# A change to a kernel

A Trainium2 kernel in raw Bass. Each change is traced through the code before it is run; then its result is given, and at the end why.

## The inputs

From the reference program:

~~~python
kernel_name = 'mk_macaron_d2_jaxref_r8_16af80'
~~~

The reference program's inputs, by name, type and shape:

~~~text
L0_attn_x: float32 [4, 1024, 128]
L0_attn_Wqkv: float32 [384, 128]
L0_attn_Wout: float32 [128, 128]
L0_attn_bout: float32 [128]
L0_ffn_router_w: float32 [8, 128]
L0_ffn_expert_bias: float32 [8]
L0_ffn_w1: float32 [8, 256, 128]
L0_ffn_w3: float32 [8, 256, 128]
L0_ffn_w2: float32 [8, 128, 256]
L0_ffn_sw1: float32 [2, 256, 128]
L0_ffn_sw3: float32 [2, 256, 128]
L0_ffn_sw2: float32 [2, 128, 256]
L1_attn_in_proj_weight: float32 [3072, 128]
L1_attn_in_proj_bias: float32 [3072]
L1_attn_out_proj_weight: float32 [128, 1024]
L1_attn_out_proj_bias: float32 [128]
L1_ffn_w_gate: float32 [352, 128]
L1_ffn_w_up: float32 [352, 128]
L1_ffn_w_down: float32 [128, 352]
~~~

## The kernel

This version passes the check below. Parts that the changes do not touch are left out, as marked.

~~~python
import concourse.bass as bass
from concourse import mybir
from contextlib import ExitStack
F32 = mybir.dt.float32
F32R = mybir.dt.float32r
ALU = mybir.AluOpType
ACT = mybir.ActivationFunctionType
AX = mybir.AxisListType
P = 128
D = 128
NT = 32
QT = 4
W = QT * P
NW = NT // QT
EPS = 1e-5
SEQ1, PER = 4, 16
class Scope:
    def __init__(self, nc, name):
        self.nc, self.name, self.stack, self.sems = nc, name, ExitStack(), []
# ... lines 20 to 22 left out
    def __exit__(self, *e):
        if self.sems:
            with self.nc.Block() as block:
                @block.gpsimd
                def _(pool):
                    for sem in self.sems:
                        pool.sem_clear(sem)
        return self.stack.__exit__(*e)
    def sb(self, name, shape, dt=F32):
        return self.stack.enter_context(self.nc.sbuf_tensor(f"{self.name}_{name}", shape, dt))
    def ps(self, name, shape, dt=F32):
        return self.stack.enter_context(self.nc.psum_tensor(f"{self.name}_{name}", shape, dt))
    def sem(self, name):
        self.sems.append(self.stack.enter_context(self.nc.semaphore(f"{self.name}_{name}")))
        return self.sems[-1]
def need(engine, sem, n):
    if not isinstance(n, int) or n > 0:
        engine.wait_ge(sem, n)
def peeled(engine, n, body):
    body(0)
    with engine.Fori(1, n) as k:
# ... lines 44 to 53 stand in the diff
    last.then_inc(step_sem, 1)
    n += 1
    dve.wait_ge(step_sem, n)
    mvv = mv[:, :].rearrange("p (t c) -> p t c", c=2)
    nc.vector.tensor_scalar(tmp[:, 0:NT], mvv[:, :, 1], EPS, None, ALU.add).then_inc(rstd_sem, 1)
    dve.wait_ge(act_sem, 1)
    nc.vector.reciprocal(rstd[:, :], std[:, :]).then_inc(step_sem, 1)
    n += 1
    dve.wait_ge(step_sem, n)
    nc.vector.tensor_tensor(tmp[:, NT:2 * NT], rstd[:, :], rstd[:, :], ALU.mult).then_inc(step_sem, 1)
    n += 1
    dve.wait_ge(step_sem, n)
    nc.vector.tensor_tensor(tmp[:, NT:2 * NT], tmp[:, NT:2 * NT], tmp[:, 0:NT], ALU.mult).then_inc(step_sem, 1)
    n += 1
    dve.wait_ge(step_sem, n)
    nc.vector.tensor_scalar(tmp[:, NT:2 * NT], tmp[:, NT:2 * NT], -0.5, 1.5, ALU.mult, ALU.add).then_inc(step_sem, 1)
    n += 1
    dve.wait_ge(step_sem, n)
    nc.vector.tensor_tensor(rstd[:, :], rstd[:, :], tmp[:, NT:2 * NT], ALU.mult).then_inc(step_sem, 1)
# ... lines 73 to 79 stand in the diff
        std, rstd, tmp = s.sb("std", [P, NT]), s.sb("rstd", [P, NT]), s.sb("tmp", [P, 2 * NT])
        xn = [s.sb(f"xn{u}", [P, W]) for u in range(2)]
        xt = [s.sb(f"xt{u}", [P, W]) for u in range(2)]
        tp = [s.ps(f"tp{u}", [P, 512]) for u in range(2)]
        lg = s.ps("lg", [P, 512])
        var_ready, std_ready, step = s.sem("var_ready"), s.sem("std_ready"), s.sem("step")
        xn_ready, xt_in_psum, high_ready, low_ready, routed = (
            s.sem(x) for x in ("xn_ready", "xt_in_psum", "high_ready", "low_ready", "routed"))
        copied = s.sem("copied")
        def columns(t, w):
            if not natural:
                return t[:, bass.ds(w * W, W)]
            return t[:, :].rearrange("p (s w n b) -> p w s n b", s=SEQ1, w=NW, b=PER)[:, bass.ds(w, 1), :, :, :]
        def source(t):
            if not natural:
                return t[:, 0:W]
            return t[:, :].rearrange("p (w n s b) -> p w s n b", w=1, s=SEQ1, b=PER)
        with nc.Block() as block:
# ... lines 98 to 136 stand in the diff
                    if router:
                        for u in range(2):
                            w = 2 * k + u
                            pe.wait_ge(copied, w + 1)
                            for j in range(QT):
                                nc.tensor.matmul(lg[:, bass.ds((w * QT + j) * 8, 8)], xt[u][:, j * P:(j + 1) * P], router[0][:, :],
                                                 start=True, stop=True).then_inc(routed, 1)
                peeled(pe, NW // 2, tiles)
        if router:
            with nc.Block() as block:
                @block.vector
                def _(dve):
                    nc.vector.tensor_copy(router[1][:, :], lg[:, 0:NT * 8])
E_ROUTED, E_SHARED, HID = 8, 2, 256
# ... lines 151 to 193 stand in the diff
            one1, one2, comb = r.sb("one1", [P, NT, 8]), r.sb("one2", [P, NT, 8]), r.sb("comb", [P, NT * 8])
            m1, m2, r1, dif, ex, den, g1, g2 = (r.sb(n, [P, NT]) for n in ("m1", "m2", "r1", "dif", "ex", "den", "g1", "g2"))
            tp = r.ps("tp", [P, 512])
            step, gap_ready, exp_ready, comb_ready, comb_transposed = (
                r.sem(x) for x in ("step", "gap_ready", "exp_ready", "comb_ready", "comb_transposed"))
            comb_kept, sent = r.sem("comb_kept"), r.sem("sent")
            wide = lambda t: t[:, :].unsqueeze(2).to_broadcast([P, NT, 8])
            rankv = rank[:, :].unsqueeze(1).to_broadcast([P, NT, 8])
            with nc.Block() as block:
                @block.vector
                def _(dve):
# ... lines 205 to 210 left out
                    done(v.tensor_tensor(L[:, :, :], logits[:, :].rearrange("p (t e) -> p t e", e=8),
                                         Wt["rb"][:, :].unsqueeze(1).to_broadcast([P, NT, 8]), ALU.add))
# ... lines 213 to 222 left out
                    v.tensor_tensor(dif[:, :], m2[:, :], m1[:, :], ALU.subtract).then_inc(gap_ready, 1)
# ... lines 224 to 229 left out
                    v.tensor_tensor(comb[:, :].rearrange("p (t e) -> p t e", e=8), one1[:, :, :], one2[:, :, :],
                                    ALU.add).then_inc(comb_ready, 1)
                    dve.wait_ge(comb_transposed, 2)
                    for i in range(2):
                        v.tensor_copy(combT[i][:, :], tp[:, i * P:(i + 1) * P]).then_inc(comb_kept, 1)
                @block.scalar
                def _(act):
                    act.wait_ge(gap_ready, 1)
                    nc.scalar.activation(ex[:, :], dif[:, :], ACT.Exp).then_inc(exp_ready, 1)
                @block.tensor
                def _(pe):
                    pe.wait_ge(comb_ready, 1)
                    for i in range(2):
                        nc.tensor.transpose(tp[:, i * P:(i + 1) * P], comb[:, i * P:(i + 1) * P], ident[:, :]).then_inc(comb_transposed, 1)
                @block.sync
                def _(sp):
                    sp.wait_ge(comb_kept, 2)
                    for i in range(2):
                        sp.dma_start(C["comb_dram"][i * P:(i + 1) * P, :], combT[i][:, :]).then_inc(sent, 16)
                    sp.wait_ge(sent, 32)
# ... lines 250 to 258 left out
        row_ready = [s.sem(f"row_ready{u}") for u in range(2)]
        cb_ready, gate_ready, up_ready, silu_ready, scaled, h_ready = (
            s.sem(x) for x in ("cb_ready", "gate_ready", "up_ready", "silu_ready", "scaled", "h_ready"))
# ... lines 262 to 265 left out
            def _(sp):
                def rows(k):
                    for u in range(2):
                        need(sp, cb_ready, 2 * k)
                        sp.dma_start(row[u][:, :].rearrange("a (r c) -> a r c", c=P),
                                     C["comb_dram"][bass.ds((2 * k + u) * QT * 8, QT * 8), :].unsqueeze(0)).then_inc(row_ready[u], 16)
                peeled(sp, NW // 2, rows)
            @block.gpsimd
            def _(pool):
                for w in range(NW):
                    pool.wait_ge(row_ready[w % 2], 16 * (w // 2 + 1))
                    if w >= 2:
                        pool.wait_ge(h_ready, NCH * (w - 2) + 2 * E_ROUTED)
                    nc.gpsimd.partition_broadcast(cb[w % 2][:, :], row[w % 2][:, :], P).then_inc(cb_ready, 1)
# ... lines 280 to 308 left out
                        last = nc.tensor.matmul(o[:, :], Wt["w2"][:, i * D:(i + 1) * D], h[i % 2][:, :],
                                                start=(i == 0), stop=(i == NCH - 1)).then_inc(h_used, 1)
# ... lines 311 to 367 left out
class Steps:
    def __init__(self, engine, sem, base=0):
        self.engine, self.sem, self.base, self.n = engine, sem, base, 0
# ... lines 371 to 379 left out
BLK = 16
# ... lines 381 to 384 left out
class Quantised:
    def __init__(self, engine, sem, base, src, y, m, am, sc, rs, used=None):
        self.st = Steps(engine, sem, base)
        self.src, self.y, self.m = (t[:, :, :] for t in (src, y, m))
        self.am, self.sc, self.rs = am[:, :], sc[:, :], rs[:, :]
        self.used = used
# ... lines 391 to 396 left out
        s.st.count(v.tensor_reduce(s.am, s.src, AX.X, ALU.max, apply_absolute_value=True))
# ... lines 398 to 420 left out
def load_fp4_weights(nc, C, s):
    d, ident = C["dram"], C["ident"]
    wgT, wuT, wdT = s.sb("wgT", [P, INNER]), s.sb("wuT", [P, INNER]), s.sb("wdT", [P, 3 * D])
    NB = (2 * 3 * P + INNER) // BLK
    with Scope(nc, s.name + "_fload") as t:
        raw, y, m = t.sb("raw", [P, NB * BLK]), t.sb("y", [P, NB, BLK]), t.sb("m", [P, NB, BLK])
        am, sc, rs = t.sb("am", [P, NB]), t.sb("sc", [P, NB]), t.sb("rs", [P, NB])
        tp = [t.ps(f"tp{i}", [P, 512]) for i in range(3)]
        loaded, zeroed, step, qstep, quantised, turned = (t.sem(x) for x in ("loaded", "zeroed", "step", "qstep", "quantised", "turned"))
        with nc.Block() as block:
            @block.sync
            def _(sp):
                sp.wait_ge(zeroed, 1)
                for i, n in enumerate(("w_gate", "w_up")):
                    for c, (a, k) in enumerate(IC):
                        o = (3 * i + c) * P
                        sp.dma_start(raw[0:k, o:o + P], d[n][a:a + k, :]).then_inc(loaded, 16)
                sp.dma_start(raw[:, 6 * P:], d["w_down"]).then_inc(loaded, 16)
# ... lines 439 to 453 left out
            def _(pe):
                pe.wait_ge(quantised, 1)
                for i in range(2):
                    for c, (a, k) in enumerate(IC):
                        o = (3 * i + c) * P
                        nc.tensor.transpose(tp[i][:, a:a + k], raw[0:k, o:o + P], ident[0:k, 0:k])
                for c, (a, k) in enumerate(IC):
                    if k < P:
                        a = INNER - P
                    last = nc.tensor.transpose(tp[2][:, c * D:(c + 1) * D], raw[:, 6 * P + a:6 * P + a + P], ident[:, :])
                last.then_inc(turned, 1)
    return dict(wgT=wgT, wuT=wuT, wdT=wdT)
TP2 = 2
NP2 = NT // TP2
XB, HB = TP2 * D // BLK, TP2 * INNER // BLK
LAG = 2
def fp4_stage(nc, C, name, Wt):
    X, ident = C["X"], C["ident"]
    with Scope(nc, name) as s:
        stats, mv = s.sb("stats", [P, NT * 6]), s.sb("mv", [P, NT * 2])
        std, rstd, tmp, shift = s.sb("std", [P, NT]), s.sb("rstd", [P, NT]), s.sb("tmp", [P, 2 * NT]), s.sb("shift", [P, NT])
        xn, xy, xm, xq = (s.sb(n, [P, XB, BLK]) for n in ("xn", "xy", "xm", "xq"))
# ... lines 476 to 481 left out
        var_ready, std_ready, stat_step, shift_ready, xn_ready, xq_ready = (
# ... lines 483 to 487 left out
        with nc.Block() as block:
# ... lines 489 to 549 left out
            def _(act):
# ... lines 551 to 554 left out
                def normalise(k, first):
                    if not first:
                        need(act, xstep, QSTEPS * (k - 1) + SRC_READ)
                    for j in range(TP2):
                        t = k * TP2 + j
                        a.activation(xn[:, :, :].rearrange("p n b -> p (n b)")[:, j * D:(j + 1) * D], X[:, bass.ds(t * D, D)],
                                     ACT.Identity, bias=shift[:, bass.ds(t, 1)], scale=rstd[:, bass.ds(t, 1)]).then_inc(xn_ready, 1)
# ... lines 562 to 594 left out
            def _(pe):
# ... lines 596 to 618 left out
                def down(k):
                    pe.wait_ge(hT_ready, k + 1)
                    need(pe, x_updated, k)
                    for j in range(TP2):
                        for c in range(3):
                            last = nc.tensor.matmul(op[:, j * D:(j + 1) * D], hT[:, (3 * j + c) * P:(3 * j + c + 1) * P],
                                                    Wt["wdT"][:, c * D:(c + 1) * D], start=(c == 0), stop=(c == 2))
# ... lines 626 to 632 left out
                        gate_up(k + 1)
                    if down_too:
                        down(k - 1)
                turn_x(0)
                gate_up(0)
                step(0, True, False)
                with pe.Fori(1, NP2 - 1) as k:
                    step(k, True, True)
                step(NP2 - 1, False, True)
                step(NP2, False, True)
# ... lines 643 to 694 stand in the diff
        qb = [s.sb(f"qb{u}", [P, W]) for u in range(2)]
        kz = [s.sb(f"kz{u}", [P, 2, W]) for u in range(2)]
        md = s.sb("md", [P, 4 * 2 * SEQ1, PER])
        Cc, Dc, Ec, Pn = (s.sb(n, [P, QT * HEADS1, SEQ1]) for n in ("Cc", "Dc", "Ec", "Pn"))
        mx, sm, ri = (s.sb(n, [P, QT * HEADS1]) for n in ("mx", "sm", "ri"))
        xsh, xsl = s.sb("xsh", [P, W], F32R), s.sb("xsl", [P, W], F32R)
        vb = [s.sb(f"vb{u}", [P, W]) for u in range(2)]
        pm = [s.sb(f"pm{u}", [P, 8, 2, SEQ1, PER]) for u in range(2)]
        pt = [s.sb(f"pt{u}", [P, 8 * P]) for u in range(2)]
        ab = s.sb("ab", [P, 4 * P])
        pq, pk, pS, pV, pA, pO = (s.ps(n, [P, 512]) for n in ("pq", "pk", "pS", "pV", "pA", "pO"))
        pT = s.ps("pT", [P, 1024])
        q_ready, k_ready, q_kept, k_kept, s_ready, masked, reduced = (
            s.sem(x) for x in ("q_ready", "k_ready", "q_kept", "k_kept", "s_ready", "masked", "reduced"))
        v_ready, v_kept, x_copied, expanded, t_ready, t_kept, pv_ready, a_kept, o_done, o_added = (
            s.sem(x) for x in ("v_ready", "v_kept", "x_copied", "expanded", "t_ready", "t_kept", "pv_ready", "a_kept", "o_done", "o_added"))
        zeroed, soft, shifted, exp_done, p_ready, bias_added = (
            s.sem(x) for x in ("zeroed", "soft", "shifted", "exp_done", "p_ready", "bias_added"))
# ... lines 713 to 722 left out
        with nc.Block() as block:
            @block.tensor
            def _(pe):
# ... lines 726 to 731 left out
                def slot(w, r, on):
                    i = 8 * w + r
                    if on(L_QK):
# ... lines 735 to 737 left out
                        split3(pq[:, :], slice(r * P, (r + 1) * P), xh[:, xs], xl[:, xs], False).then_inc(q_ready, 1)
                        need(pe, k_kept, 2 * j)
                        split3(pk[:, :], slice(INNER1 + r * P, INNER1 + (r + 1) * P), xh[:, xs], xl[:, xs], False).then_inc(k_ready, 1)
# ... lines 741 to 817 left out
            def _(dve):
                v = nc.vector
                flat = lambda t: t[:, :, :]
                def slot(w, r, on):
# ... lines 822 to 827 left out
                            v.tensor_scalar(kz[r % 2][o, par, :], pk[o, :], Wt["bqk"][o, CH1 + r:CH1 + r + 1], None, ALU.add).then_inc(k_kept, 1)
# ... lines 829 to 833 left out
                    if on(L_S):
# ... lines 835 to 838 left out
                        v.tensor_tensor(md[:, :, :], pS[:, :].rearrange("p (n b) -> p n b", b=PER),
                                        mask16[:, :].unsqueeze(1).to_broadcast([P, 32, PER]), ALU.mult).then_inc(masked, 1)
                    if on(L_OUT) and (r - L_OUT) % 2 == 1:
# ... lines 842 to 844 left out
                        v.tensor_tensor(xs, pO[:, 0:D], xs, ALU.add).then_inc(o_added, 1)
                    if on(L_S):
# ... lines 847 to 849 left out
                        v.tensor_reduce(Cc[:, :, :].rearrange("p (g h) t -> p g (h t)", g=QT)[:, :, rr * 8:rr * 8 + 8],
                                        md[:, :, :].rearrange("p (g m) b -> p g m b", g=QT), AX.X, ALU.add).then_inc(reduced, 1)
                    if r == 0 and on(1):
# ... lines 853 to 858 left out
                        v.tensor_tensor(Dc[:, :, :], Cc[:, :, :], b(mx), ALU.subtract).then_inc(shifted, 1)
                    if r == 1 and on(2):
# ... lines 861 to 867 left out
                        v.tensor_tensor(Pn[:, :, :], Ec[:, :, :], b(ri), ALU.mult).then_inc(p_ready, 1)
                for u in range(2):
                    v.memset(kz[u][:, :, :], 0.0).then_inc(zeroed, 1)
                xs = X[:, :].rearrange("p (t f) -> p t f", f=D)
                v.tensor_tensor(xs, xs, Wt["bo"][:, :].unsqueeze(1).to_broadcast([P, NT, D]), ALU.add).then_inc(bias_added, 1)
                dve.wait_ge(zeroed, 2)
# ... lines 874 to 876 left out
            def _(pool):
                g = nc.gpsimd
                LE = L_TURN - 1
                def slot(w, r, on):
                    i = 8 * w + r
                    if on(LE):
# ... lines 883 to 888 left out
                        src = Pn[:, gp * HEADS1 + 8 * u:gp * HEADS1 + 8 * u + 8, :].rearrange("p h t -> p (h t)")
                        for gg in range(2):
                            g.tensor_tensor(pm[rr % 2][:, :, gg, :, :].rearrange("p h t b -> p h t b"),
                                            src.rearrange("p (h t) -> p h t", t=SEQ1).unsqueeze(3).to_broadcast([P, 8, SEQ1, PER]),
                                            mask2[:, gg * PER:(gg + 1) * PER].unsqueeze(1).unsqueeze(1).to_broadcast([P, 8, SEQ1, PER]),
                                            ALU.mult).then_inc(expanded, 1)
                    if r == 1 and on(9):
                        need(pool, v_ready, 8 * (w - 1))
                        for dst, src in ((xsh, xh), (xsl, xl)):
                            g.tensor_copy(dst[:, :], src[:, bass.ds((w - 1) * W, W)].bitcast(F32)).then_inc(x_copied, 1)
                slots(pool, slot)
HEADS0, DH0 = 16, 8
SEQ0, BATCH0 = 1024, 4
# ... lines 902 to 947 stand in the diff
        aT = s.sb("aT", [P, NT * P])
        with Scope(nc, name + "v") as t:
            xs = [[t.sb(f"xs{u}{n}", [P, W], F32R) for n in "hl"] for u in range(2)]
            pv = [t.ps(f"pv{u}", [P, 512]) for u in range(2)]
            ones_set, bias_added, x_copied, v_ready, v_kept = (t.sem(x) for x in ("ones_set", "bias_added", "x_copied", "v_ready", "v_kept"))
            with nc.Block() as block:
                @block.vector
                def _(dve):
                    nc.vector.memset(V[:, :, :, :], 1.0).then_inc(ones_set, 1)
                    xt = X[:, :].rearrange("p (t f) -> p t f", f=D)
                    nc.vector.tensor_tensor(xt, xt, Wt["bo"][:, :].unsqueeze(1).to_broadcast([P, NT, D]), ALU.add)
                    dve.wait_ge(ones_set, 1)
                    with dve.Fori(0, NW // 2) as k:
                        for u in range(2):
                            dve.wait_ge(v_ready, 2 * k + u + 1)
                            nc.vector.tensor_copy(
                                V[:, bass.ds((2 * k + u) * QT, QT), :, 0:DH0],
                                pv[u][:, :].rearrange("p (t h d) -> p t h d", t=QT, h=HEADS0)).then_inc(v_kept, 1)
                def copies(e, copy, n):
                    def pair(k):
                        for u in range(2):
                            need(e, v_ready, 2 * k)
                            copy(xs[u][n][:, :], (xh, xl)[n][:, bass.ds((2 * k + u) * W, W)].bitcast(F32)).then_inc(x_copied, 1)
                    peeled(e, NW // 2, pair)
                @block.scalar
                def _(act):
                    copies(act, lambda o, i: nc.scalar.activation(o, i, ACT.Copy), 0)
                @block.gpsimd
                def _(pool):
                    copies(pool, nc.gpsimd.tensor_copy, 1)
                @block.tensor
                def _(pe):
                    def pair(k):
                        for u in range(2):
                            pe.wait_ge(x_copied, 4 * k + 4)
                            need(pe, v_kept, 2 * k)
                            for j in range(QT):
                                c = slice(j * P, (j + 1) * P)
                                for xx, w, a, b in ((0, "wvh", True, False), (1, "wvh", False, False), (0, "wvl", False, True)):
                                    last = nc.tensor.matmul(pv[u][:, c], xs[u][xx][:, c], Wt[w][:, :], start=a, stop=b)
                            last.then_inc(v_ready, 1)
                    peeled(pe, NW // 2, pair)
# ... lines 990 to 997 left out
        v_copied, y_added = s.sem("v_copied"), s.sem("y_added")
# ... lines 999 to 1002 left out
        ready, q_proj, k_proj, q_high, k_high, q_split, k_split, k_masked = (
            s.sem(x) for x in ("ready", "q_proj", "k_proj", "q_high", "k_high", "q_split", "k_split", "k_masked"))
        sm_ready, maxed, mstep, m_wide, m_turned, m_kept, st_ready, exp_done, pv_done = (
            s.sem(x) for x in ("sm_ready", "maxed", "mstep", "m_wide", "m_turned", "m_kept", "st_ready", "exp_done", "pv_done"))
        o_kept, o_turned, rec_done, o_normed, fin_turned, fin_kept, y_ready = (
            s.sem(x) for x in ("o_kept", "o_turned", "rec_done", "o_normed", "fin_turned", "fin_kept", "y_ready"))
# ... lines 1009 to 1035 left out
        with nc.Block() as block:
            @block.tensor
            def _(pe):
# ... lines 1039 to 1110 left out
                def values(G, kt, g, sv):
                    need(pe, exp_done, NE * G + 4 * kt + 4)
                    if kt == 0:
                        need(pe, o_kept, G)
                    lo = kt * P
                    for a, z in ([(lo, 512), (512, SEQ0)] if lo < 512 else [(lo, SEQ0)]):
                        for h in range(4):
                            last = mm(pO[32 * h:32 * h + DH0 + 1, a:z], vcur[:, kt, 4 * g + h, :],
                                      Pr[kt % 2][:, h, a:z], start=(kt == 0), stop=(kt == (3 if z == 512 else 7)))
                    last.then_inc(pv_done, 1)
# ... lines 1121 to 1211 left out
            def _(dve):
# ... lines 1213 to 1267 left out
                def epilogue():
                    output(NG - 1, G0 - 1)
                    for w in range(NW):
                        need(dve, y_ready, w + 1)
                        xs = X[:, w * W:(w + 1) * W]
                        v.tensor_tensor(xs, pM[w % 2][:, :], xs, ALU.add).then_inc(y_added, 1)
                v.memset(parts[:, :, :, :], -BIG).then_inc(ready, 1)
                v.memset(pO[:, :], 0.0).then_inc(ready, 1)
                v.memset(mw[:, :, :], 0.0).then_inc(ready, 1)
                dve.wait_ge(ready, 4)
                groups(dve, prologue, boundary, main, epilogue)
            @block.gpsimd
            def _(pool):
                g_ = nc.gpsimd
                def main(sv, g):
                    G = 4 * sv + g
                    if g == 0:
                        need(pool, pv_done, KT * G)
                        g_.tensor_copy(vcur[:, :, :, :].rearrange("p k h c -> p (k h c)"),
                                       V[:, bass.ds(sv * KT, KT), :, :].rearrange("p k h c -> p (k h c)")).then_inc(v_copied, 1)
                g_.memset(K4[96:P, :].bitcast(F32), 1.0).then_inc(ready, 1)
                pool.wait_ge(ready, 4)
                groups(pool, lambda: None, lambda sv, g: None, main, lambda: None)
def build(nc, d, out):
    with Scope(nc, "k") as s:
        BF16 = mybir.dt.bfloat16
        X = s.sb("X", [P, NT * D])
        C = dict(X=X, ident=s.sb("ident", [P, P]), rank=s.sb("rank", [P, E_ROUTED]),
# ... lines 1296 to 1298 left out
        C["comb_dram"] = nc.dram_tensor("comb_scratch", [NT * E_ROUTED, P], F32).ap()
        with Scope(nc, "c") as t:
            masks = t.sb("masks", [P, 2, P])
            loaded = t.sem("loaded")
            with nc.Block() as block:
                @block.sync
                def _(sp):
                    for dst, src in ((X[:, :], "x"), (C["ident"][:, :], "c_ident"), (C["rank"][:, :], "c_rank"),
                                     (masks[:, 0, :], "c_after_query"), (masks[:, 1, :], "c_after_key"),
                                     (C["headmask"][:, :], "c_headmask"), (C["mask16"][:, :], "c_mask16"),
                                     (C["mask2"][:, :], "c_mask2")):
                        sp.dma_start(dst, d[src]).then_inc(loaded, 16)
                @block.vector
                def _(dve):
                    dve.wait_ge(loaded, 8 * 16)
                    nc.vector.tensor_copy(C["identb"][:, :], C["ident"][:, :])
                    nc.vector.tensor_copy(C["after_query"][:, :], masks[:, 0, :])
                    nc.vector.tensor_copy(C["after_key"][:, :], masks[:, 1, :])
        def with_parts(name, run):
# ... lines 1318 to 1330 stand in the diff
            with nc.Block() as block:
                @block.sync
                def _(sp):
                    sp.dma_start(out, X[:, :]).then_inc(stored, 16)
                    sp.wait_ge(stored, 16)
def kernel(**inputs):
    import numpy as np
    import concourse.bacc as bacc
    from concourse.bass_utils import run_bass_kernel_spmd
# ... lines 1340 to 1342 left out
    down = lambda w: c(w.reshape(-1, D, HID // P, P).transpose(3, 0, 2, 1).reshape(P, -1))
# ... lines 1344 to 1348 left out
        for quad in range(3):
            headmask[32 * quad + 8 * h:32 * quad + 8 * h + 8, h] = 1.0
        headmask[[96 + h, 100 + h], h] = -1.0
    after = np.where(p[None] > p[:, None], NEG, 0.0).astype(np.float32)
# ... lines 1353 to 1374 left out
~~~

## The check

Each version is built for the chip and then run in the instruction-level simulator with its race detector on. The run must end, and the outputs must be finite and agree with the reference within bounds. A version can fail by a data race, a semaphore race, a deadlock, NaN or inf, wrong values, a read of memory that it has not written, or a refusal by the build. The simulator fills memory that was never written with NaN and refuses most reads of bytes that still belong to an earlier tile. The race detector takes semaphore waits and drains, with what follows from them, as order. Queue order serves between TensorE's matmuls and transposes, except in the row-tile case below; on another engine it does not order a compute instruction's write after an earlier compute instruction's read, whatever the distance. It also counts as data races, when nothing orders them, two engines on one PSUM bank and 32-partition quadrant, reads included; two matmuls from different row tiles of one tiling mode into one bank and quadrant; and two Pool instructions in which different Q7 cores both read or both write the same 16 partitions, the cores being counted from each operand's start partition. A wait on an engine's compute instruction covers its earlier compute instructions. Most reads of SBUF or PSUM bytes last written under another tensor's name are refused, padding included.

## Change 1, to the kernel above

~~~diff
--- before.py
+++ after.py
@@ -44,10 +44,10 @@
         body(k)
 def emit_norm_statistics(nc, dve, act_sem, rstd_sem, step_sem, steps, X, stats, mv, std, rstd, tmp):
     n = steps
-    with dve.Fori(0, NT // 4) as k:
-        for j in range(4):
-            nc.vector.bn_stats(stats[:, bass.ds((4 * k + j) * 6, 6)], X[:, bass.ds((4 * k + j) * D, D)]).then_inc(step_sem, 1)
-    n += NT
+    for t in range(NT):
+        last = nc.vector.bn_stats(stats[:, t * 6:t * 6 + 6], X[:, t * D:(t + 1) * D])
+    last.then_inc(step_sem, 1)
+    n += 1
     dve.wait_ge(step_sem, n)
     for k in range(NT):
         last = nc.vector.bn_aggr(mv[:, 2 * k:2 * k + 2], stats[:, 6 * k:6 * k + 6])
@@ -73,7 +73,20 @@
     n += 1
     dve.wait_ge(step_sem, n)
     return n
-def norm_transposed(nc, C, name, natural=False, router=None):
+class Loading:
+    def begin(self, t):
+        pass
+    def sync(self, sp):
+        pass
+    def scalar(self, act):
+        pass
+    def pool(self, pool):
+        pass
+    def tensor(self, pe):
+        pass
+    def vector(self, dve):
+        pass
+def norm_transposed(nc, C, name, load, natural=False, router=None):
     X, ident, xh, xl = C["X"], C["ident"], C["xh"], C["xl"]
     with Scope(nc, name) as s:
         stats, mv = s.sb("stats", [P, NT * 6]), s.sb("mv", [P, NT * 2])
@@ -98,39 +111,54 @@
             @block.vector
             def _(dve):
                 n = emit_norm_statistics(nc, dve, std_ready, var_ready, step, 0, X, stats, mv, std, rstd, tmp)
-                def tiles(k):
+                def normalise(w, u):
+                    need(dve, xt_in_psum, QT * (w - 1))
+                    for j in range(QT):
+                        t = w * QT + j
+                        nc.vector.tensor_scalar(xn[u][:, j * P:(j + 1) * P], X[:, bass.ds(t * D, D)],
+                                                mv[:, bass.ds(2 * t, 1)], rstd[:, bass.ds(t, 1)],
+                                                ALU.subtract, ALU.mult).then_inc(xn_ready, 1)
+                def rest(w, u):
+                    dve.wait_ge(high_ready, w + 1)
+                    nc.vector.tensor_tensor(columns(xl, w), source(tp[u]), columns(xh, w).bitcast(F32), ALU.subtract).then_inc(low_ready, 1)
+                for u in range(2):
+                    normalise(u, u)
+                with dve.Fori(0, NW // 2 - 1) as k:
                     for u in range(2):
-                        w = 2 * k + u
-                        need(dve, xt_in_psum, QT * 2 * k)
-                        for j in range(QT):
-                            t = w * QT + j
-                            nc.vector.tensor_scalar(xn[u][:, j * P:(j + 1) * P], X[:, bass.ds(t * D, D)],
-                                                    mv[:, bass.ds(2 * t, 1)], rstd[:, bass.ds(t, 1)],
-                                                    ALU.subtract, ALU.mult).then_inc(xn_ready, 1)
-                    for u in range(2):
-                        w = 2 * k + u
-                        dve.wait_ge(high_ready, w + 1)
-                        nc.vector.tensor_tensor(columns(xl, w), source(tp[u]), columns(xh, w).bitcast(F32), ALU.subtract).then_inc(low_ready, 1)
-                peeled(dve, NW // 2, tiles)
+                        rest(2 * k + u, u)
+                        normalise(2 * k + 2 + u, u)
+                for u in range(2):
+                    rest(NW - 2 + u, u)
+                load.vector(dve)
+            @block.sync
+            def _(sp):
+                load.sync(sp)
+            @block.gpsimd
+            def _(pool):
+                load.pool(pool)
             @block.scalar
             def _(act):
+                load.scalar(act)
                 act.wait_ge(var_ready, 1)
                 nc.scalar.activation(std[:, :], tmp[:, 0:NT], ACT.Sqrt).then_inc(std_ready, 1)
                 def tiles(k):
                     for u in range(2):
                         w = 2 * k + u
                         act.wait_ge(xt_in_psum, QT * (w + 1))
+                        nc.scalar.activation(columns(xh, w), source(tp[u]), ACT.Copy).then_inc(high_ready, 1)
                         if router:
-                            need(act, routed, QT * 2 * k)
+                            need(act, routed, QT * (w - 1))
                             nc.scalar.activation(xt[u][:, :], tp[u][:, 0:W], ACT.Copy).then_inc(copied, 1)
-                        nc.scalar.activation(columns(xh, w), source(tp[u]), ACT.Copy).then_inc(high_ready, 1)
                 peeled(act, NW // 2, tiles)
             @block.tensor
             def _(pe):
+                load.tensor(pe)
                 def tiles(k):
                     for u in range(2):
                         w = 2 * k + u
-                        need(pe, low_ready, 2 * k)
+                        need(pe, low_ready, w - 1)
+                        if router:
+                            need(pe, copied, w - 1)
                         for j in range(QT):
                             pe.wait_ge(xn_ready, QT * w + j + 1)
                             nc.tensor.transpose(tp[u][:, j * P:(j + 1) * P], xn[u][:, j * P:(j + 1) * P], ident[:, :]).then_inc(xt_in_psum, 1)
@@ -151,43 +179,46 @@
 E_ALL = E_ROUTED + E_SHARED
 NCH = E_ALL * HID // P
 BIG = 3.0e38
-def load_moe_weights(nc, C, s):
-    d = C["dram"]
-    w1h, w1l, w3h, w3l = (s.sb(n, [P, E_ALL * HID], F32R) for n in ("w1h", "w1l", "w3h", "w3l"))
-    w2 = s.sb("w2", [P, NCH * D])
-    rw, rb = s.sb("rw", [P, E_ROUTED]), s.sb("rb", [P, E_ROUTED])
-    with Scope(nc, s.name + "_load") as t:
-        raw = [t.sb(f"raw{i}", [P, E_ALL * HID]) for i in range(2)]
-        loaded = [t.sem("w1_loaded"), t.sem("w3_loaded")]
-        w2_loaded, high_done = t.sem("w2_loaded"), t.sem("high_done")
-        nr = E_ROUTED * HID
-        with nc.Block() as block:
-            @block.sync
-            def _(sp):
-                for i, (a, b) in enumerate((("w1", "sw1"), ("w3", "sw3"))):
-                    sp.dma_start(raw[i][:, 0:nr], d[a]).then_inc(loaded[i], 16)
-                    sp.dma_start(raw[i][:, nr:], d[b]).then_inc(loaded[i], 16)
-                sp.dma_start(w2[:, 0:E_ROUTED * 2 * D], d["w2"]).then_inc(w2_loaded, 16)
-                sp.dma_start(w2[:, E_ROUTED * 2 * D:], d["sw2"]).then_inc(w2_loaded, 16)
-                sp.dma_start(rw[:, :], d["router_w"]).then_inc(w2_loaded, 16)
-                sp.dma_start(rb[:, :], d["router_b"].to_broadcast([P, E_ROUTED])).then_inc(w2_loaded, 16)
-                sp.wait_ge(w2_loaded, 64)
-            @block.scalar
-            def _(act):
-                for i, h in enumerate((w1h, w3h)):
-                    act.wait_ge(loaded[i], 32)
-                    nc.scalar.activation(h[:, :], raw[i][:, :], ACT.Copy).then_inc(high_done, 1)
-            @block.vector
-            def _(dve):
-                for i, (h, l) in enumerate(((w1h, w1l), (w3h, w3l))):
-                    dve.wait_ge(high_done, i + 1)
-                    nc.vector.tensor_tensor(l[:, :], raw[i][:, :], h[:, :].bitcast(F32), ALU.subtract)
-    return dict(w1h=w1h, w1l=w1l, w3h=w3h, w3l=w3l, w2=w2, rw=rw, rb=rb)
-def moe_stage(nc, C, name, Wt):
+class MoeWeights(Loading):
+    def __init__(self, nc, C, s):
+        self.nc, self.d = nc, C["dram"]
+        self.w1h, self.w1l, self.w3h, self.w3l = (s.sb(n, [P, E_ALL * HID], F32R) for n in ("w1h", "w1l", "w3h", "w3l"))
+        self.w2 = s.sb("w2", [P, NCH * D])
+        self.rw, self.rb = s.sb("rw", [P, E_ROUTED]), s.sb("rb", [P, E_ROUTED])
+    def begin(self, t):
+        self.raw = [t.sb(f"raw{i}", [P, E_ALL * HID]) for i in range(2)]
+        self.loaded = [t.sem("w1_loaded"), t.sem("w3_loaded")]
+        self.router_loaded, self.w2_loaded, self.high_done = t.sem("router_loaded"), t.sem("w2_loaded"), t.sem("high_done")
+    def sync(self, sp):
+        d, nr = self.d, E_ROUTED * HID
+        for i, (a, b) in enumerate((("w1", "sw1"), ("w3", "sw3"))):
+            sp.dma_start(self.raw[i][:, 0:nr], d[a]).then_inc(self.loaded[i], 16)
+            sp.dma_start(self.raw[i][:, nr:], d[b]).then_inc(self.loaded[i], 16)
+        sp.dma_start(self.rw[:, :], d["router_w"]).then_inc(self.router_loaded, 16)
+        sp.dma_start(self.rb[:, :], d["router_b"].to_broadcast([P, E_ROUTED])).then_inc(self.router_loaded, 16)
+        sp.dma_start(self.w2[:, 0:E_ROUTED * 2 * D], d["w2"]).then_inc(self.w2_loaded, 16)
+        sp.dma_start(self.w2[:, E_ROUTED * 2 * D:], d["sw2"]).then_inc(self.w2_loaded, 16)
+        sp.wait_ge(self.w2_loaded, 32)
+    def scalar(self, act):
+        for i, h in enumerate((self.w1h, self.w3h)):
+            act.wait_ge(self.loaded[i], 32)
+            self.nc.scalar.activation(h[:, :], self.raw[i][:, :], ACT.Copy).then_inc(self.high_done, 1)
+    def pool(self, pool):
+        for i, (h, l) in enumerate(((self.w1h, self.w1l), (self.w3h, self.w3l))):
+            pool.wait_ge(self.high_done, i + 1)
+            self.nc.gpsimd.tensor_tensor(l[:, :], self.raw[i][:, :], h[:, :].bitcast(F32), ALU.subtract)
+    def tensor(self, pe):
+        pe.wait_ge(self.router_loaded, 32)
+    def ready(self):
+        return dict(w1h=self.w1h, w1l=self.w1l, w3h=self.w3h, w3l=self.w3l, w2=self.w2, rw=self.rw, rb=self.rb)
+def moe_stage(nc, C, name, load):
     X, ident, xh, xl, rank = C["X"], C["ident"], C["xh"], C["xl"], C["rank"]
     with Scope(nc, name) as s:
         logits = s.sb("logits", [P, NT * 8])
-        norm_transposed(nc, C, name + "n", router=(Wt["rw"], logits))
+        with Scope(nc, name + "_load") as t:
+            load.begin(t)
+            norm_transposed(nc, C, name + "n", load, router=(load.rw, logits))
+        Wt = load.ready()
         combT = [s.sb(f"combT{i}", [P, P]) for i in range(2)]
         with Scope(nc, name + "_route") as r:
             L, eq, L2 = r.sb("L", [P, NT, 8]), r.sb("eq", [P, NT, 8]), r.sb("L2", [P, NT, 8])
@@ -643,52 +674,48 @@
 HEADS1, DH1 = 16, 64
 INNER1 = HEADS1 * DH1
 CH1 = INNER1 // P
-def load_attention1_weights(nc, C, s):
-    d = C["dram"]
-    wh, wl = s.sb("wh", [P, 3 * INNER1], F32R), s.sb("wl", [P, 3 * INNER1], F32R)
-    wo, bqk, bv = s.sb("wo", [P, CH1 * D]), s.sb("bqk", [P, 2 * CH1]), s.sb("bv", [P, CH1])
-    bo = s.sb("bo", [P, D])
-    with Scope(nc, s.name + "_aload") as t:
-        raw = t.sb("raw", [P, 3 * INNER1])
-        bvw, ones = t.sb("bvw", [P, CH1 * P]), t.sb("ones", [P, P])
-        pb = t.ps("pb", [P, 512])
-        loaded, small_loaded, high_done, ones_ready, spread, bias_ready = (
-            t.sem(x) for x in ("loaded", "small_loaded", "high_done", "ones_ready", "spread", "bias_ready"))
-        with nc.Block() as block:
-            @block.sync
-            def _(sp):
-                sp.dma_start(raw[:, :], d["in_w"]).then_inc(loaded, 16)
-                sp.dma_start(wo[:, :], d["out_w"]).then_inc(small_loaded, 16)
-                sp.dma_start(bqk[:, :], d["in_b"][:, 0:2 * CH1]).then_inc(small_loaded, 16)
-                sp.dma_start(bv[:, :], d["in_b"][:, 2 * CH1:3 * CH1]).then_inc(small_loaded, 16)
-                sp.dma_start(bo[:, :], d["out_b"].to_broadcast([P, D])).then_inc(small_loaded, 16)
-            @block.scalar
-            def _(act):
-                act.wait_ge(loaded, 16)
-                nc.scalar.activation(wh[:, :], raw[:, :], ACT.Copy).then_inc(high_done, 1)
-            @block.vector
-            def _(dve):
-                nc.vector.memset(ones[:, :], 1.0).then_inc(ones_ready, 1)
-                dve.wait_ge(ones_ready, 1)
-                dve.wait_ge(small_loaded, 64)
-                for c in range(CH1):
-                    last = nc.vector.tensor_scalar(bvw[:, c * P:(c + 1) * P], ones[:, :], bv[:, c:c + 1], None, ALU.mult)
-                last.then_inc(spread, 1)
-                dve.wait_ge(high_done, 1)
-                nc.vector.tensor_tensor(wl[:, :], raw[:, :], wh[:, :].bitcast(F32), ALU.subtract)
-                dve.wait_ge(bias_ready, 1)
-                nc.vector.tensor_tensor(bo[:, :], bo[:, :], pb[:, 0:D], ALU.add)
-            @block.tensor
-            def _(pe):
-                pe.wait_ge(spread, 1)
-                for c in range(CH1):
-                    last = nc.tensor.matmul(pb[:, 0:D], bvw[:, c * P:(c + 1) * P], wo[:, c * D:(c + 1) * D],
-                                            start=(c == 0), stop=(c == CH1 - 1))
-                last.then_inc(bias_ready, 1)
-    return dict(wh=wh, wl=wl, wo=wo, bqk=bqk, bo=bo)
-def attention1_stage(nc, C, name, Wt):
+class Attention1Weights(Loading):
+    def __init__(self, nc, C, s):
+        self.nc, self.d = nc, C["dram"]
+        self.wh, self.wl = s.sb("wh", [P, 3 * INNER1], F32R), s.sb("wl", [P, 3 * INNER1], F32R)
+        self.wo, self.bqk, self.bo = s.sb("wo", [P, CH1 * D]), s.sb("bqk", [P, 2 * CH1]), s.sb("bo", [P, D])
+    def begin(self, t):
+        self.raw, self.bv, self.bvw = t.sb("raw", [P, 3 * INNER1]), t.sb("bv", [P, CH1]), t.sb("bvw", [P, CH1, P])
+        self.pb = t.ps("pb", [P, 512])
+        self.loaded, self.small_loaded, self.high_done, self.spread, self.bias_ready = (
+            t.sem(x) for x in ("loaded", "small_loaded", "high_done", "spread", "bias_ready"))
+    def sync(self, sp):
+        d = self.d
+        sp.dma_start(self.raw[:, :], d["in_w"]).then_inc(self.loaded, 16)
+        sp.dma_start(self.wo[:, :], d["out_w"]).then_inc(self.small_loaded, 16)
+        sp.dma_start(self.bqk[:, :], d["in_b"][:, 0:2 * CH1]).then_inc(self.small_loaded, 16)
+        sp.dma_start(self.bv[:, :], d["in_b"][:, 2 * CH1:3 * CH1]).then_inc(self.small_loaded, 16)
+        sp.dma_start(self.bo[:, :], d["out_b"].to_broadcast([P, D])).then_inc(self.small_loaded, 16)
+    def scalar(self, act):
+        act.wait_ge(self.loaded, 16)
+        self.nc.scalar.activation(self.wh[:, :], self.raw[:, :], ACT.Copy).then_inc(self.high_done, 1)
+    def pool(self, pool):
+        pool.wait_ge(self.small_loaded, 64)
+        self.nc.gpsimd.tensor_copy(self.bvw[:, :, :], self.bv[:, :].unsqueeze(2).to_broadcast([P, CH1, P])).then_inc(self.spread, 1)
+        pool.wait_ge(self.high_done, 1)
+        self.nc.gpsimd.tensor_tensor(self.wl[:, :], self.raw[:, :], self.wh[:, :].bitcast(F32), ALU.subtract)
+    def tensor(self, pe):
+        pe.wait_ge(self.spread, 1)
+        for c in range(CH1):
+            last = self.nc.tensor.matmul(self.pb[:, 0:D], self.bvw[:, c, :], self.wo[:, c * D:(c + 1) * D],
+                                         start=(c == 0), stop=(c == CH1 - 1))
+        last.then_inc(self.bias_ready, 1)
+    def vector(self, dve):
+        dve.wait_ge(self.bias_ready, 1)
+        self.nc.vector.tensor_tensor(self.bo[:, :], self.bo[:, :], self.pb[:, 0:D], ALU.add)
+    def ready(self):
+        return dict(wh=self.wh, wl=self.wl, wo=self.wo, bqk=self.bqk, bo=self.bo)
+def attention1_stage(nc, C, name, load):
     X, ident, xh, xl, mask16, mask2 = C["X"], C["ident"], C["xh"], C["xl"], C["mask16"], C["mask2"]
-    norm_transposed(nc, C, name + "n")
+    with Scope(nc, name + "_load") as t:
+        load.begin(t)
+        norm_transposed(nc, C, name + "n", load)
+    Wt = load.ready()
     NU = CH1 * NW
     L_QK, L_S, L_TURN, L_V, L_PV, L_OUT = 0, 1, 10, 10, 11, 12
     with Scope(nc, name) as s:
@@ -902,46 +929,47 @@
 G0 = HEADS0 // 4
 KT = SEQ0 // P
 NEG = -1.0e30
-def load_attention0_weights(nc, C, s):
-    d = C["dram"]
-    qk = {n: s.sb(n, [P, G0, 4, 32], F32R) for n in ("wqh", "wql", "wkh", "wkl")}
-    wvh, wvl = s.sb("wvh", [P, D], F32R), s.sb("wvl", [P, D], F32R)
-    wo, bo = s.sb("wo", [P, D]), s.sb("bo", [P, D])
-    with Scope(nc, s.name + "_zload") as t:
-        raw, high, low = t.sb("raw", [P, 3 * D]), t.sb("high", [P, 3 * D], F32R), t.sb("low", [P, 3 * D], F32R)
-        loaded, zeroed, high_done, low_done = (t.sem(x) for x in ("loaded", "zeroed", "high_done", "low_done"))
-        with nc.Block() as block:
-            @block.sync
-            def _(sp):
-                sp.dma_start(raw[:, :], d["qkv_w"]).then_inc(loaded, 16)
-                sp.dma_start(wo[:, :], d["wout"]).then_inc(loaded, 16)
-                sp.dma_start(bo[:, :], d["bout"].to_broadcast([P, D])).then_inc(loaded, 16)
-                sp.wait_ge(loaded, 48)
-            @block.vector
-            def _(dve):
-                v = nc.vector
-                for n in qk.values():
-                    v.memset(n[:, :, :, :].bitcast(F32), 0.0).then_inc(zeroed, 1)
-                dve.wait_ge(high_done, 1)
-                v.tensor_tensor(low[:, :], raw[:, :], high[:, :].bitcast(F32), ALU.subtract).then_inc(low_done, 1)
-                dve.wait_ge(zeroed, 4)
-                dve.wait_ge(low_done, 1)
-                for src, names in ((high, ("wqh", "wkh")), (low, ("wql", "wkl"))):
-                    for i, n in enumerate(names):
-                        w = src[:, i * D:(i + 1) * D].bitcast(F32).rearrange("p (g c) -> p g c", g=G0)
-                        for quad in range(3):
-                            v.tensor_copy(qk[n][:, :, quad, :], w)
-                v.tensor_copy(wvh[:, :], high[:, 2 * D:3 * D].bitcast(F32))
-                v.tensor_copy(wvl[:, :], low[:, 2 * D:3 * D].bitcast(F32))
-            @block.scalar
-            def _(act):
-                act.wait_ge(loaded, 48)
-                nc.scalar.activation(high[:, :], raw[:, :], ACT.Copy).then_inc(high_done, 1)
-    return dict(qk, wvh=wvh, wvl=wvl, wo=wo, bo=bo)
-def attention0_stage(nc, C, name, Wt):
+class Attention0Weights(Loading):
+    def __init__(self, nc, C, s):
+        self.nc, self.d = nc, C["dram"]
+        self.qk = {n: s.sb(n, [P, G0, 4, 32], F32R) for n in ("wqh", "wql", "wkh", "wkl")}
+        self.wvh, self.wvl = s.sb("wvh", [P, D], F32R), s.sb("wvl", [P, D], F32R)
+        self.wo, self.bo = s.sb("wo", [P, D]), s.sb("bo", [P, D])
+    def begin(self, t):
+        self.raw, self.high, self.low = t.sb("raw", [P, 3 * D]), t.sb("high", [P, 3 * D], F32R), t.sb("low", [P, 3 * D], F32R)
+        self.loaded, self.zeroed, self.high_done, self.low_done = (t.sem(x) for x in ("loaded", "zeroed", "high_done", "low_done"))
+    def sync(self, sp):
+        d = self.d
+        sp.dma_start(self.raw[:, :], d["qkv_w"]).then_inc(self.loaded, 16)
+        sp.dma_start(self.wo[:, :], d["wout"]).then_inc(self.loaded, 16)
+        sp.dma_start(self.bo[:, :], d["bout"].to_broadcast([P, D])).then_inc(self.loaded, 16)
+    def scalar(self, act):
+        act.wait_ge(self.loaded, 48)
+        self.nc.scalar.activation(self.high[:, :], self.raw[:, :], ACT.Copy).then_inc(self.high_done, 1)
+    def pool(self, pool):
+        g_ = self.nc.gpsimd
+        for n in self.qk.values():
+            g_.memset(n[:, :, :, :].bitcast(F32), 0.0).then_inc(self.zeroed, 1)
+        pool.wait_ge(self.high_done, 1)
+        g_.tensor_tensor(self.low[:, :], self.raw[:, :], self.high[:, :].bitcast(F32), ALU.subtract).then_inc(self.low_done, 1)
+        pool.wait_ge(self.zeroed, 4)
+        pool.wait_ge(self.low_done, 1)
+        for src, names in ((self.high, ("wqh", "wkh")), (self.low, ("wql", "wkl"))):
+            for i, n in enumerate(names):
+                w = src[:, i * D:(i + 1) * D].bitcast(F32).rearrange("p (g c) -> p g c", g=G0)
+                for quad in range(3):
+                    g_.tensor_copy(self.qk[n][:, :, quad, :], w)
+        g_.tensor_copy(self.wvh[:, :], self.high[:, 2 * D:3 * D].bitcast(F32))
+        g_.tensor_copy(self.wvl[:, :], self.low[:, 2 * D:3 * D].bitcast(F32))
+    def ready(self):
+        return dict(self.qk, wvh=self.wvh, wvl=self.wvl, wo=self.wo, bo=self.bo)
+def attention0_stage(nc, C, name, load):
     X, ident, identb, xh, xl = C["X"], C["ident"], C["identb"], C["xh"], C["xl"]
     after_query, after_key, headmask = C["after_query"], C["after_key"], C["headmask"]
-    norm_transposed(nc, C, name + "n", natural=True)
+    with Scope(nc, name + "_load") as t:
+        load.begin(t)
+        norm_transposed(nc, C, name + "n", load, natural=True)
+    Wt = load.ready()
     NG = G0 * BATCH0
     with Scope(nc, name) as s:
         V = s.sb("V", [P, NT, HEADS0, DH0 + 1])
@@ -1318,13 +1346,13 @@
             with Scope(nc, name) as t:
                 C["xh"], C["xl"] = t.sb("xh", [P, NT * P], F32R), t.sb("xl", [P, NT * P], F32R)
                 run(t)
-        with_parts("s1", lambda t: moe_stage(nc, C, "m1", load_moe_weights(nc, C, t)))
-        with_parts("s2", lambda t: attention0_stage(nc, C, "z", load_attention0_weights(nc, C, t)))
-        with_parts("s3", lambda t: moe_stage(nc, C, "m2", load_moe_weights(nc, C, t)))
+        with_parts("s1", lambda t: moe_stage(nc, C, "m1", MoeWeights(nc, C, t)))
+        with_parts("s2", lambda t: attention0_stage(nc, C, "z", Attention0Weights(nc, C, t)))
+        with_parts("s3", lambda t: moe_stage(nc, C, "m2", MoeWeights(nc, C, t)))
         with Scope(nc, "s4") as t:
             fp4 = load_fp4_weights(nc, C, t)
             fp4_stage(nc, C, "f1", fp4)
-            with_parts("s5", lambda u: attention1_stage(nc, C, "a", load_attention1_weights(nc, C, u)))
+            with_parts("s5", lambda u: attention1_stage(nc, C, "a", Attention1Weights(nc, C, u)))
             fp4_stage(nc, C, "f2", fp4)
         with Scope(nc, "o") as t:
             stored = t.sem("stored")
~~~

### Trace

**1. Hunks in order.**
- `emit_norm_statistics`: the `bn_stats` loop is unrolled, with one `step_sem` increment on `last` and `n += 1`.
- `Loading`: empty hooks; `norm_transposed` gains `load`.
- DVE body: `normalise`/`rest` are software-pipelined over `xn[u]`, `tp[u]`, `xl`; the `xt_in_psum` wait changes; sync and gpsimd bodies are added.
- ACT body: `load.scalar` comes first; the `xh` copy (`high_ready`) now precedes the `xt` copy (`copied`); the `routed` wait becomes `QT*(w-1)`.
- PE body: `load.tensor` comes first; waits become `low_ready >= w-1` and `copied >= w-1`.
- `MoeWeights`: new `router_loaded`, `w2_loaded` waits for 32, the low subtract moves to Pool, and `raw` lives across the norm.
- `Attention1Weights`: `bvw` becomes a Pool broadcast copy, `wl` moves to Pool, the `pb` matmuls join the norm's PE stream.
- `Attention0Weights`: memsets, subtract and copies move to Pool; the SP wait on `loaded` is dropped.
- `build`: passes the loader objects.

**2. Statistics.** The 32 `bn_stats` write disjoint 6-column slices of `stats`. `last.then_inc(step_sem, 1)` makes the count 1, and `dve.wait_ge(step_sem, n)` waits for 1. A wait on the last instruction covers the earlier ones, so `bn_aggr` reads complete data. Later counts are relative to `n` and stay consistent.

**3. `xn[u]` reuse.** Can `normalise(w)` overwrite `xn[u]` while the transposes of `w-2` still read it?
- Those transposes end at count `4*(w-2)+4 = 4*(w-1)`, which is the wait.
- w=0: -4, an int, skipped. w=1: 0, skipped. w=2: 4. w=5: 16. w=7: 24.
- `Fori(0, 3)` gives `rest` for w=0..5 and `normalise` for w=2..7; the epilogue gives `rest(6, 0)` and `rest(7, 1)`. Every window appears once with `u = w % 2`.

**4. `tp[u]` overwrite by PE.** The transposes of window w write the bank that window w-2 used. Its readers are the `xh` copy, the `xt` copy and `rest`.
- `low_ready >= w-1` means `rest(0..w-2)` are complete. `rest(w-2)` waited on `high_ready >= w-1`, which covers the `xh` copy.
- `copied >= w-1` covers the `xt` copy of w-2.
- w=1 waits 0 (skipped in the peeled trip), w=2 waits 1, w=7 waits 6. This access is ordered.

**5. Two readers of `tp[u]`.** Are the ACT and DVE reads of one bank still kept apart when `router` is set?
- Before the change, ACT issued the `xt` copy first and the `xh` copy second, with `high_ready` on the second. The DVE wait `high_ready >= w+1` therefore covered both ACT reads.
- After the change, ACT issues `activation(columns(xh, w), source(tp[u]), ACT.Copy).then_inc(high_ready, 1)` and then `activation(xt[u][:, :], tp[u][:, 0:W], ACT.Copy).then_inc(copied, 1)`.
- `rest` has one wait, `dve.wait_ge(high_ready, w + 1)`, and then reads `source(tp[u])`. With `natural=False` that is `tp[u][:, 0:W]`: 512 fp32 columns, the whole 2 KiB bank, on all four quadrants.
- w=0: `high_ready` reaches 1 and releases `rest(0, 0)`. ACT's `routed` wait is `QT*(-1) = -4` and is skipped, so its next instruction reads `tp[0][:, 0:512]`.
- Does DVE wait for the `xt` copy? Its waits before `rest(0, 0)` are `step`, `std_ready` and `high_ready >= 1`. None is incremented at or after the `xt` copy, and DVE never waits on `copied`.
- Does ACT wait for `rest`? Its waits before the `xt` copy are the loader's, `var_ready` and `xt_in_psum >= 4`. None follows from `low_ready`.
- The Trainium skill, "PSUM — Partial Sum Buffer", states that two engines on one bank and quadrant collide, a ScalarE read with a VectorE read included. The check counts this as a data race.
- Finding: two unordered reads of one PSUM bank by ACT and DVE, in stage `m1n`, window 0. The same gap recurs at w=1, where `routed` is 0 and skipped.

**6. `xt[u]` reuse.** The router matmuls of w-2 end at `routed = 4*(w-1)`, which matches the wait. w=2 gives 4 and w=7 gives 24.

**7. Deadlock?**
- PE trip k=0 transposes w=0 and w=1, needing `xn_ready` up to 8, which the DVE prologue supplies. Its matmuls need `copied` 1 and 2, and ACT supplies both without waiting on `routed`.
- Trip k=1, w=2 needs `low_ready >= 1`, `copied >= 1` and `xn_ready >= 9`. DVE runs `rest(0)` and then `normalise(2)`, which needs `xt_in_psum >= 4`, already met.
- ACT's `xt` copy at w=2 needs `routed >= 4`, issued in PE trip 0. At w=3 it needs 8, also from trip 0.
- The last trip needs `low_ready >= 6`, from `rest(5)`, which needs the transposes of w=5 from trip 2. No cycle forms.

**8. `MoeWeights`.**
- `loaded[i]` gets two DMAs and is awaited at the full 32. `router_loaded` and `w2_loaded` are each awaited at 32, their totals.
- PE waits on `router_loaded` before reading `rw`, and `rb` is read only in a later block.
- Pool reads `raw[i]` and `h` after `high_done >= i+1`. All operands are SBUF and start at partition 0, which is legal for GpSimd. The two subtracts touch disjoint tensors.
- Whether the builder accepts an `F32R` output on a Pool `tensor_tensor` is something the Trainium skill does not say.
- Space per partition: `X` 16 KiB, `xh`/`xl` 32, four weights of 2560 fp32 40, `w2` 10, `raw` 20, `xn`/`xt` 8, small tensors under 6. About 132 KiB, far below the limit.

**9. `Attention1Weights`.**
- `bvw[:, c, :]` holds `bv[:, c]` broadcast, equal to the old `ones * bv`. It is written after `small_loaded >= 64`, four DMAs.
- PE waits on `spread`, which also covers `wo`. `vector` waits on `bias_ready` before reading `pb` and `bo`.
- PSUM: `pb`, two `tp` and `lg` take 4 of 8 banks.
- SBUF: `X` 16, fp4 weights about 4.5, `xh`/`xl` 32, `wh`/`wl` 24, `wo` 4, `raw` 12, `bvw` 4, norm about 10. It fits.
- With no router, ACT reads `tp[u]` once, and `high_ready` orders it before `rest`.

**10. `Attention0Weights`.** The dropped `sp.wait_ge(loaded, 48)` is covered by `act.wait_ge(self.loaded, 48)`. The `qk` copies follow `zeroed >= 4` and `low_done >= 1`. They write disjoint `quad` slices, with every operand starting at partition 0, so each core stays on its own 16 partitions. Quad 3 keeps the memset zeros.

**11. Weighing.** The counts, reuse waits and space close at the lines quoted. One fault remains: step 5, where no wait in either direction orders ACT's `xt` copy and DVE's `rest` on `tp[0]`. It depends on missing order rather than timing, and it falls in the first window of the first stage. A build refusal of a Pool operand would come earlier, but no printed line shows one. The forecast is a data race, a PSUM bank conflict between ScalarE and VectorE reads of `tp[u]`.

Verdict before the run: it fails with a data race (chance of passing: 4 in 100).

### Result

The version failed with a data race.

~~~text
PsumBankConflict: PSUM bank conflict (core 0): DVE READ(m1n_tp0) and the earlier Activation READ(m1n_tp0) both use PSUM bank 0, partitions 0-31, and nothing orders them: the earlier instruction is Activation instruction #5 and engine DVE is only synchronized with Activation instructions through #4.
Prior Instruction I-406 : ACT Activation out=[dt.float32@m1n_xt0_set:[[512, 128], [1, 512]]] in=[dt.float32@m1n_tp0_set:[[512, 128], [1, 512]], 0, 1, 0] func=ActivationFunctionType.Copy  update:S[m1n_copied]++1
Current Instruction I-194 : DVE TensorTensor out=[dt.float32r@s1_xl_set:R[DVE_tmp_201][[4096, 128], [1, 512]]] in=[dt.float32@m1n_tp0_set:[[512, 128], [1, 512]], dt.float32@s1_xh_set:R[DVE_tmp_199][[4096, 128], [1, 512]]] op=AluOpType.subtract  update:S[m1n_low_ready]++1
~~~

## Trying a fix

Step 5 found this. Activation instruction #5, I-406, is the `copied` read of `m1n_tp0`; DVE's I-194 is synchronized only through #4. Restoring the two copies' order makes `high_ready` cover both reads, in `m1` and `m2` alike, without another wait.

~~~diff
--- before.py
+++ after.py
@@ -146,8 +146,8 @@
                         w = 2 * k + u
                         act.wait_ge(xt_in_psum, QT * (w + 1))
-                        nc.scalar.activation(columns(xh, w), source(tp[u]), ACT.Copy).then_inc(high_ready, 1)
                         if router:
                             need(act, routed, QT * (w - 1))
                             nc.scalar.activation(xt[u][:, :], tp[u][:, 0:W], ACT.Copy).then_inc(copied, 1)
+                        nc.scalar.activation(columns(xh, w), source(tp[u]), ACT.Copy).then_inc(high_ready, 1)
                 peeled(act, NW // 2, tiles)
             @block.tensor
~~~

`rest(w)` waits for `high_ready >= w + 1`, now carried by the last ACT read of `tp[u]`, so both reads precede it. The new risk is a cycle: `high_ready` now also waits for `routed >= 4*(w-1)`. Those matmuls belong to an earlier PE trip, which needs earlier `rest` and `normalise` windows and earlier `xt` copies, so none forms. No count or space total changes. A fault hidden in the loaders' Pool work remains possible. Chance of passing: 87 in 100.

The patched version passed the check.

The check passes, so the swap cures the fault; the patched version was not run on a chip. It takes back one part of the change, the `xh` copy ahead of the `xt` copy, so `high_ready` now also waits for `routed`. Keeping the new order and adding `dve.wait_ge(copied, w + 1)` under `if router` in `rest` would mend it too. No run tested any one of the change's other hunks alone.

## Why change 1 failed

The rule comes from the check and agrees with the Trainium skill, "PSUM — Partial Sum Buffer": two engines on one bank and quadrant collide, reads against reads included. Before the change `high_ready` rode on the later ScalarE copy, and a wait on a compute instruction covers its engine's earlier compute instructions. A chip would be harmed whenever the reads overlap (not run): that page reports error status 1004 and mostly wrong data for colliding readers.

The trace in hindsight. Step 5 decided it: it named the pair of reads in the message and the swap of the two copies as the cause. Steps 3, 4, 6 and 7 hold as well.

The patched version keeps the Pool `tensor_tensor` with an `F32R` output, so the doubt of steps 8 and 11 is settled for the build and the simulator, not for the chip. The run showed no second fault. Step 9's "fp4 weights about 4.5" rested on `INNER`, whose definition is left out. Step 8's "only in a later block" for `rb` matches the one printed read; parts of `moe_stage` are left out.

To carry over. When a change reorders one engine's reads of a PSUM tile, check that some wait still orders every one of those reads against another engine's use of the same bank and quadrant, in conditional paths such as `if router` too. The semaphore may sit on the last of the reads, or a further wait may cover it. Two engines that only read one bank and quadrant also collide.
